# A change to a kernel

A Trainium2 kernel in raw Bass. Each change is traced through the code before it is run; then its result is given, and at the end why.

## The inputs

From the reference program:

~~~python
kernel_name = 'mk_hybrid_d1_jaxref_r4_8a3b77'
~~~

The reference program's inputs, by name, type and shape:

~~~text
L0_attn_a_x: float32 [8, 1024, 256]
L0_attn_a_Wq: float32 [256, 256]
L0_attn_a_Wk: float32 [256, 256]
L0_attn_a_Wv: float32 [256, 256]
L0_attn_a_Wo: float32 [256, 256]
L0_attn_b_maa_x: float32 [256]
L0_attn_b_maa_w: float32 [256]
L0_attn_b_maa_k: float32 [256]
L0_attn_b_maa_v: float32 [256]
L0_attn_b_maa_r: float32 [256]
L0_attn_b_maa_g: float32 [256]
L0_attn_b_maa_w1: float32 [256, 160]
L0_attn_b_maa_w2: float32 [5, 32, 256]
L0_attn_b_Wr: float32 [256, 256]
L0_attn_b_Wk: float32 [256, 256]
L0_attn_b_Wv: float32 [256, 256]
L0_attn_b_Wo: float32 [256, 256]
L0_attn_b_gate_w1: float32 [256, 64]
L0_attn_b_gate_w2: float32 [64, 256]
L0_attn_b_time_decay: float32 [256]
L0_attn_b_decay_w1: float32 [256, 64]
L0_attn_b_decay_w2: float32 [64, 256]
L0_attn_b_u: float32 [4, 64]
L0_attn_b_ln_g: float32 [256]
L0_attn_b_ln_b: float32 [256]
L0_ffn_w_gate: int32 [768, 256]
L0_ffn_w_up: int32 [768, 256]
L0_ffn_w_down: int32 [256, 768]
~~~

## The kernel

This version passes the check below. Parts that the changes do not touch are left out, as marked.

~~~python
import concourse.bass as bass
from concourse import mybir
from contextlib import ExitStack
NB, T, D = 8, 1024, 256
NT = T // 128
HALF = 512
NC = D // 128
NH, DH = 16, 16
HG = 4
NG = NH // HG
HID = 768
NM = HID // 128
DMIX, NMIX = 32, 5
DLOW = 64
WH = 64
NEG = -1.0e38
RING = 6
SPLIT_Q = [0, 0, 1, 1, 0, 2]
SPLIT_K = [0, 1, 0, 1, 2, 0]
# ... lines 20 to 25 stand in the diff
    out = []
    for i in range(NT):
        out.append((i, 0, min(HALF, 128 * (i + 1)), i))
        if i >= 4:
            out.append((i, HALF, 128 * (i + 1) - HALF, NT + i - 4))
    return out
# ... lines 32 to 65 stand in the diff
    add("lora", 4, "act")
    mixed = {0: [], 1: [("dech", 2, "act")], 2: [("gateh", 2, "act")], 3: [("w", 4, "act"), ("r", 4, "act")],
             4: [("g", 4, "act"), ("k", 4, "act"), ("vb", 4, "act")]}
    for n in range(NMIX):
        p.extend(("mix", 4 * n + i, "dve") for i in range(4))
        for m in mixed[n]:
            add(*m)
# ... lines 73 to 82 stand in the diff
NTH = {(kind, i): n for n, (kind, i, _) in enumerate(PLAN)}
_seen = {"act": 0, "dve": 0}
RANK = []
# ... lines 86 to 88 left out
def build(nc, x_in, w_at, cs, b_vec, b_mat, ffn_w, consts, out, stop_after=None):
# ... lines 90 to 93 left out
    with ctx:
        def sb(name, shape, dt=f32):
            return ctx.enter_context(nc.sbuf_tensor(name, shape, dt))
        sems = []
        def sem(name):
            s = ctx.enter_context(nc.semaphore(name))
            sems.append(s)
            return s
        xres = sb("xres", [128, NT, D])
        xT = sb("xT", [128, NC, 1 + T])
        attn = sb("attn", [128, NT, HG, 128])
# ... lines 105 to 111 stand in the diff
        bm = sb("bm", [128, NC, 4 * D])
        mw1 = sb("mw1", [128, NC, NMIX * DMIX])
# ... lines 114 to 116 left out
        lng = sb("lng", [128, 2, D])
        vec = sb("vec", [128, 8, NC])
# ... lines 119 to 125 stand in the diff
        stats = sb("stats", [128, NT, 6])
        mv = sb("mv", [128, NT, 2])
# ... lines 128 to 135 left out
        ARENA = 27 * 1024
        arena = sb("arena", [128, ARENA])
# ... lines 138 to 146 left out
        kst = take(8192, bf16).rearrange("p (h t) -> p h t", h=NH)
        ptf = take(6144)
        pt = ptf.rearrange("p (u h t) -> p u h t", u=3, h=HG)
        spl = ptf.bitcast(bf16).rearrange("p (m q s t) -> p m q s t", m=2, q=2, s=3)
        vp = take(4096).rearrange("p (i h d) -> p i h d", i=NT, h=NH)
        rden = take(1024).rearrange("p (f t) -> p f t", f=2)
        ta = [spare[:, 2 * k:2 * k + 2, :] for k in range(4)]
# ... lines 154 to 159 left out
        xx, zT = ct(xx_f), ct(xx_f)
        xxx_f = take(2048)
        xxx, kn = ct(xxx_f), xxx_f.rearrange("p (c n i) -> p c n i", c=NC, n=NT)
        lora_f = take(2048)
        lora, S = ct(lora_f), lora_f[:, 0:1024].rearrange("p (c n j) -> p c n j", c=NC, n=NT)
# ... lines 165 to 171 left out
        tot = ct(take(2048))
        vt = take(2048).rearrange("p (i n) -> p i n", i=NT)
# ... lines 174 to 176 left out
        PB = [ctx.enter_context(nc.psum_tensor(f"PB{i}", [128, 512], f32)) for i in range(8)]
# ... lines 178 to 180 left out
        filled = sem("psum_filled")
        act_emptied = sem("act_emptied")
        dve_emptied = sem("dve_emptied")
        x_loaded = [sem(f"x_loaded{i}") for i in (0, 1)]
        arena_set = sem("arena_set")
# ... lines 186 to 188 left out
        ln_rstd = [sem(f"ln_rstd{k}") for k in range(4)]
# ... lines 190 to 195 stand in the diff
        lo_done = sem("lo_done")
        parts_out = [sem(f"parts_out{m}") for m in (0, 1)]
        stacked = [sem(f"stacked{m}") for m in (0, 1)]
        aug_chain = sem("aug_chain")
# ... lines 200 to 205 stand in the diff
        xx_done = sem("xx_done")
# ... lines 207 to 216 left out
        s_chain = sem("s_chain")
# ... lines 218 to 225 left out
        def bank(kind, i):
            return PB[NTH[kind, i] % RING]
        def wait_filled(eng, kind, i):
            eng.wait_ge(filled, NTH[kind, i] + 1)
        def wait_emptied(eng, kind, i):
            n = NTH[kind, i]
            eng.wait_ge(emptied[PLAN[n][2]], RANK[n])
        def wait_bank(eng, kind, i):
            n = NTH[kind, i] - RING
            if n >= 0:
                eng.wait_ge(emptied[PLAN[n][2]], RANK[n])
        with nc.Block() as block:
            @block.sync
# ... lines 239 to 249 stand in the diff
                    load(bm[:, :, D * k:D * k + D], b_mat[k].rearrange("(c p) n -> p c n", p=128))
                load(mw1[:, :, :], b_mat[4].rearrange("(c p) n -> p c n", p=128))
# ... lines 252 to 257 left out
                load(low2[DLOW:128, 1, :], b_mat[9])
                load(vec[:, :, :], b_vec[0].rearrange("p (k c) -> p k c", c=NC))
# ... lines 260 to 274 stand in the diff
                pool.memset(mw2[:, :, :], 0.0).then_inc(s_zero, 1)
# ... lines 276 to 278 left out
                pool.memset(arena[:, 10000:10001], 0.0).then_inc(s_zero, 1)
                pool.memset(augf[:, :], 0.0).then_inc(s_zero, 1)
            @block.vector
            def _(dve):
                dve.wait_ge(s_w, 16 * NLOAD)
# ... lines 284 to 288 left out
                dve.tensor_copy(identb[:, :], ident[:, :]).then_inc(s_cast, 1)
        with nc.Fori(0, NB) as b:
            with nc.Block() as block:
                @block.sync
                def _(sp):
                    xv = x_in[bass.ds(b, 1), :, :].rearrange("a (i p) c -> p (a i) c", p=128)
                    ov = out[bass.ds(b, 1), :, :].rearrange("a (i p) c -> p (a i) c", p=128)
                    for f in (0, 1):
# ... lines 297 to 303 stand in the diff
                            for blk in range(6):
                                dst = (qst, kst)[q][DH * blk:DH * blk + DH, 8 * m:8 * m + 8, :]
                                part = (SPLIT_Q, SPLIT_K)[q][blk]
                                src = parts[m, q, part, :, :].rearrange("(h d) t -> d h t", d=DH)
                                sp.dma_start(dst, src).then_inc(stacked[m], 16)
                    for g in range(NG):
                        wait_emptied(sp, "aug", g)
                        for r in range(3):
                            sp.dma_start(qst[AUG + r:AUG + r + 1, HG * g:HG * g + HG, :],
                                         augT[32 * r:32 * r + 32, g % 2, :]).then_inc(aug_loaded[g], 16)
                    for f in (0, 1):
                        k = {1: 0, 2: 1, 3: 2}.get(stop_after, 3)
                        sp.wait_ge(resid[k], 2 * f + 2)
                        sp.dma_start(ov[:, 4 * f:4 * f + 4, :], xres[:, 4 * f:4 * f + 4, :]).then_inc(stored, 16)
                    sp.wait_ge(stored, 32)
                @block.gpsimd
                def _(pool):
                    pool.memset(vp[:, :, :, DH:2 * DH], 0.0).then_inc(arena_set, 1)
# ... lines 322 to 329 stand in the diff
                        pool.tensor_scalar(v, v, 1e-5, 1.0, ALU.add, ALU.mult).then_inc(ln_eps[k], 1)
                        pool.wait_ge(ln_eps[k], f + 1)
# ... lines 332 to 349 stand in the diff
                    ln_scale(2, 0)
# ... lines 351 to 372 left out
                    for l in range(LEVELS):
                        m = 1 << l
                        tm = wdec if l == 0 else tot[:, :, 1024 - 1024 // (m // 2) // 1:1024 - 1024 // m // 1 + 0]
                        for c in range(NC):
                            wait_filled(pool, "level", 4 * l + 2 * c + 1)
                            kv = kk[:, c, :].rearrange("p (n a m) -> p n a m", a=2, m=m)[:, :, 0, :]
# ... lines 379 to 382 left out
                    for n in range(4):
# ... lines 384 to 393 left out
                        pool.tensor_tensor(zh, zh, r, ALU.mult).then_inc(gn_chain, 1)
                        pool.wait_ge(gn_chain, 3 * n + 1)
                        pool.tensor_tensor(z, z, lng[:, 1:2, :].broadcast_to([128, 2, D]), ALU.add).then_inc(gn_chain, 1)
                        pool.wait_ge(gn_chain, 3 * n + 2)
                        pool.tensor_tensor(z, z, gt[:, 2 * n:2 * n + 2, :], ALU.mult).then_inc(gn_chain, 1)
                    ln_scale(3, 0)
# ... lines 400 to 407 stand in the diff
                                           ACT.Copy).then_inc(act_emptied, 1)
# ... lines 409 to 431 stand in the diff
                            j, f = UNITS[u]
                            n = HALF * (f + 1) - max(HALF * f, 128 * j)
                            U = g * len(UNITS) + u
                            wait_filled(act, "score", g * NPC + k)
# ... lines 436 to 442 stand in the diff
                        for f in (0, 1):
                            act.activation(attn[:, 4 * f:4 * f + 4, g, :],
# ... lines 445 to 452 stand in the diff
                            act.activation(tb[:, e % 2, :], bank(f"gu{k}", 2 * e)[:, :], ACT.Tanh,
# ... lines 454 to 505 left out
                def _(dve):
# ... lines 507 to 517 left out
                    def residual(kind, n, s, scale=None):
# ... lines 519 to 525 left out
                        dve.wait_ge(dve_emptied, RANK[NTH[kind, n]])
# ... lines 527 to 532 left out
                    for f in (0, 1):
                        dve.wait_ge(x_loaded[f], 16)
# ... lines 535 to 577 stand in the diff
                        dve.wait_ge(aug_chain, 6 * g + 1)
                        dve.tensor_scalar(aug[:, 0, :, :], mg[:, :, 0:8], -1.0, None, ALU.mult).then_inc(aug_chain, 1)
                        dve.wait_ge(aug_chain, 6 * g + 2)
                        dve.scalar_tensor_tensor(out=af, in0=mg[:, :, 0:8], scalar=-1.0, in1=aug[:, 0, :, :],
                                                 op0=ALU.mult, op1=ALU.subtract).then_inc(aug_chain, 1)
# ... lines 583 to 585 left out
                        dve.tensor_tensor(af, af, aug[:, 1, :, :], ALU.subtract).then_inc(aug_chain, 1)
                        dve.wait_ge(aug_chain, 6 * g + 5)
                        dve.tensor_copy(aug[:, 2, :, :], af).then_inc(aug_chain, 1)
                        wait_filled(dve, "aug", g)
# ... lines 590 to 599 stand in the diff
                        def down(n):
                            residual(f"dn{k}", n, k, 0.5 * S8 * S8 * S8)
                        for e in range(2 * NM):
# ... lines 603 to 605 left out
                            dve.scalar_tensor_tensor(out=u, in0=tb[:, e % 2, :], scalar=1.0,
                                                     in1=bank(f"gu{k}", 2 * e)[:, :], op0=ALU.add,
                                                     op1=ALU.mult).then_inc(dve_emptied, 1)
# ... lines 609 to 653 left out
                    for l in range(LEVELS):
                        m = 1 << l
                        tm = wdec if l == 0 else tot[:, :, 1024 - 1024 // (m // 2):1024 - 1024 // m]
                        for c in range(NC):
                            for q in (0, 1):
# ... lines 659 to 663 left out
                                dve.copy_predicated(a, mk, bank("level", n)[:, :].rearrange("p (a b m) -> p a b m", a=8, m=m)
                                                    ).then_inc(dve_emptied, 1)
                            for h in (0, 1):
# ... lines 667 to 669 left out
                                if l:
# ... lines 671 to 693 stand in the diff
                        if n >= 2:
                            dve.wait_ge(gn_chain, 3 * (n - 2) + 1)
                        ps = bank("y", n)[:, :].rearrange("p (a j) -> p a j", j=WH)
                        for a in range(8):
                            dve.bn_stats(gst[:, a, :], ps[:, a, :]).then_inc(gn_stat, 1)
# ... lines 699 to 703 left out
                        dve.tensor_tensor(z.rearrange("p i (h j) -> p i h j", j=WH),
                                          bank("y", n)[:, :].rearrange("p (i h j) -> p i h j", i=2, j=WH),
                                          gmv[:, n % 2, :, 0:1].rearrange("p (i h) a -> p i h a", i=2).broadcast_to([128, 2, 4, WH]),
                                          ALU.subtract).then_inc(dve_emptied, 1)
                        dve.wait_ge(dve_emptied, RANK[NTH["y", n]])
                        dve.tensor_tensor(z, z, lng[:, 0:1, :].broadcast_to([128, 2, D]), ALU.mult).then_inc(gn_lng, 1)
                    for n in range(4):
                        residual("ob", n, 2)
                    ffn(3, 1)
# ... lines 713 to 720 stand in the diff
                                i = 4 * f + j
                                pe.wait_ge(ln_out[k], i + 1)
                                last = pe.transpose(bank(f"ln{k}", n)[:, 128 * j:128 * j + 128],
                                                    xn[:, i, 128 * c:128 * c + 128], ident[:, :])
                            last.then_inc(filled, 1)
                    def xcols(c, f):
# ... lines 727 to 749 stand in the diff
                        h, (i, s0, n, col) = g * HG + k // len(PIECES), PIECES[k % len(PIECES)]
                        wait_bank(pe, "max", g * NPC + k)
                        ps = bank("max", g * NPC + k)
# ... lines 753 to 758 left out
                    def score_item(g, k):
# ... lines 760 to 764 left out
                        ps = bank("score", g * NPC + k)
# ... lines 766 to 770 left out
                        last.then_inc(filled, 1)
                    def pv(g, u):
# ... lines 773 to 775 left out
                        U = g * len(UNITS) + u
# ... lines 777 to 805 stand in the diff
                                    pv(s - 1, (k - LAG) // HG - 2)
# ... lines 807 to 809 left out
                        if s < NG:
                            pe.wait_ge(aug_chain, 6 * s + 6)
# ... lines 812 to 822 stand in the diff
                                last = mm(bank("o", n)[:, D * a:D * a + D], attn[:, 2 * n + a, g, :], wo[:, g, :],
                                          start=(g == 0), stop=(g == NG - 1))
                        last.then_inc(filled, 1)
                    def ffn(k):
                        def down(n):
# ... lines 828 to 830 left out
                            for a in (0, 1):
                                for m in range(NM):
                                    i = 2 * n + a
# ... lines 834 to 843 stand in the diff
                                    last = mm(bank(f"gu{k}", 2 * NM * f + e)[:, :],
                                              wgu[:, c, HID * r + 128 * m:HID * r + 128 * m + 128], xcols(c, f),
                                              start=(c == 0), stop=(c == NC - 1))
                                last.then_inc(filled, 1)
# ... lines 848 to 916 left out
                    for n in range(8):
# ... lines 918 to 920 left out
                        for a in (0, 1):
                            ch = 2 * q + a
# ... lines 923 to 926 left out
                    for l in range(LEVELS):
                        m = 1 << l
                        for c in range(NC):
                            for q in (0, 1):
# ... lines 931 to 935 left out
                                for a in range(4):
                                    ch = 4 * q + a
# ... lines 938 to 940 left out
                                last.then_inc(filled, 1)
                    for n in range(4):
# ... lines 943 to 945 left out
                        for a in range(4):
                            ch = 4 * (n % 2) + a
# ... lines 948 to 967 stand in the diff
                                c, h = hd // 2, hd % 2
                                o = bank("y", n)[:, D * a + WH * hd:D * a + WH * hd + WH]
                                last = mm(o, A[:, c, ch, h, :], vt[:, ch, WH * hd:WH * hd + WH], start=True, stop=(ch == 0))
# ... lines 971 to 993 stand in the diff
STOP = None
def kernel(**inputs):
    import numpy as np
# ... lines 997 to 1006 stand in the diff
# ... lines 1007 to 1013 left out
    cos = np.concatenate([np.cos(ang)] * 2, 1).T
    sin = np.concatenate([-np.sin(ang), np.sin(ang)], 1).T
# ... lines 1016 to 1023 stand in the diff
        t = np.array([2 * m * b + m + r for b in range(64 // m) for r in range(m)])[None, :]
        masks.append((p // (2 * m) == t // (2 * m)) & (p % (2 * m) < m))
    arrays["ci"] = np.concatenate(masks + [p == q], 1).astype(np.int32)
    arrays = {"in_" + k: np.ascontiguousarray(v) for k, v in arrays.items()}
# ... lines 1028 to 1034 stand in the diff
    return run(nc, [arrays], core_ids=[0]).results[0]["out"]
~~~

## The check

Each version is built for the chip and then run in the instruction-level simulator with its race detector on. The run must end, and the outputs must be finite and agree with the reference within bounds. A version can fail by a data race, a semaphore race, a deadlock, NaN or inf, wrong values, a read of memory that it has not written, or a refusal by the build. The simulator fills memory that was never written with NaN and refuses most reads of bytes that still belong to an earlier tile.

## Change 1, to the kernel above

~~~diff
--- before.py
+++ after.py
@@ -20,6 +20,7 @@
 AUG = DH * 6
 MIX_ORDER = [0, 4, 3, 1, 2]
 LEVELS = 7
+ROTATE = [16 * (i // 16) + (i + 8) % 16 for i in range(32)]
 def score_units():
     return [(j, f) for j in range(NT) for f in (0, 1) if 128 * j < HALF * (f + 1)]
 def max_pieces():
@@ -32,34 +33,37 @@
 UNITS = score_units()
 PIECES = max_pieces()
 NPC = len(PIECES) * HG
-LAG = 6
+KV_ORDER = [0, 2, 1, 3]
+QK_AT = [6, 12, 20, 28]
+LAG = 9
 def psum_plan():
     p = []
     def add(kind, n, who):
         p.extend((kind, i, who) for i in range(n))
     def ffn(k):
-        add(f"ln{k}", 4, "act")
+        add(f"ln{k}", 2, "act")
         for f in (0, 1):
             for e in range(2 * NM):
+                if f == 0 and e == 4:
+                    p.extend((f"ln{k}", i, "act") for i in (2, 3))
                 p.append((f"gu{k}", 2 * NM * f + e, "dve"))
                 if f == 1 and e in (3, 7):
                     p.append((f"dn{k}", e // 4, "dve"))
         p.extend((f"dn{k}", i, "dve") for i in (2, 3))
-    add("ln0", 4, "act")
-    add("qk", 16, "dve")
+    for f in (0, 1):
+        p.extend(("ln0", 2 * f + i, "act") for i in (0, 1))
+        p.extend(("qk", 2 * f + i, "dve") for i in (0, 1))
+    add("v", 4, "act")
     for s in range(NG + 1):
         for k in range(NPC + LAG):
             if s < NG and k < NPC:
                 p.append(("max", s * NPC + k, "dve"))
-            if s == 0 and k < 24 and k % 6 == 5:
-                p.append(("v", k // 6, "act"))
-            if s >= 2 and k == 5:
-                p.extend(("den", 2 * (s - 2) + f, "dve") for f in (0, 1))
+            if s == 0 and k in QK_AT:
+                p.append(("qk", 4 + QK_AT.index(k), "dve"))
             if s >= 1 and k >= LAG:
                 p.append(("score", (s - 1) * NPC + k - LAG, "act"))
         if s < NG:
             p.append(("aug", s, "dve"))
-    p.extend(("den", 2 * (NG - 1) + f, "dve") for f in (0, 1))
     add("o", 4, "dve")
     ffn(1)
     add("ln2", 4, "act")
@@ -73,10 +77,11 @@
     add("diag", 8, "dve")
     add("level", LEVELS * 4, "dve")
     add("kt", 4, "act")
-    add("kv", 4, "dve")
+    p.extend(("kv", n, "dve") for n in KV_ORDER)
     add("y", 4, "dve")
-    add("zt", 4, "act")
-    add("ob", 4, "dve")
+    for f in (0, 1):
+        p.extend(("zt", 2 * f + i, "act") for i in (0, 1))
+        p.extend(("ob", 2 * f + i, "dve") for i in (0, 1))
     ffn(3)
     return p
 PLAN = psum_plan()
@@ -105,7 +110,7 @@
         xn = attn[:, :, :, :].rearrange("p i g t -> p i (g t)")[:, :, 0:D]
         spare = attn[:, :, :, :].rearrange("p i g t -> p i (g t)")[:, :, D:2 * D]
         rope = sb("rope", [128, 2, T])
-        wqkv = sb("wqkv", [128, NC, 5 * D])
+        wqkv = sb("wqkv", [128, NC, 3 * D])
         wo = sb("wo", [128, NG, D])
         wgu = sb("wgu", [128, NC, 2 * HID])
         wd = sb("wd", [128, NM, D])
@@ -119,7 +124,8 @@
         ident = sb("ident", [128, 128])
         identb = sb("identb", [128, 128], bf16)
         causal = sb("causal", [128, 2, 128], bf16)
-        denrow = sb("denrow", [128, 128])
+        sumT = sb("sumT", [128, 2, HALF])
+        recip = sb("recip", [128, 2, HALF // 32])
         lmask = sb("lmask", [128, LEVELS, 64], i32)
         dmask = sb("dmask", [128, 128], i32)
         half_neg = sb("half_neg", [128, 8])
@@ -190,6 +196,7 @@
         ln_out = [sem(f"ln_out{k}") for k in range(4)]
         resid = [sem(f"resid{k}") for k in range(4)]
         roped = sem("roped")
+        rot_chain = sem("rot_chain")
         hi_done = sem("hi_done")
         rem_done = sem("rem_done")
         mid_done = sem("mid_done")
@@ -200,6 +207,7 @@
         aug_loaded = [sem(f"aug_loaded{g}") for g in range(NG)]
         pv_units = sem("pv_units")
         pv_copied = sem("pv_copied")
+        den_chain = sem("den_chain")
         attn_normed = sem("attn_normed")
         tanh_done = [sem("tanh_done1"), sem("tanh_done3")]
         gate_done = [sem("gate_done1"), sem("gate_done3")]
@@ -239,11 +247,11 @@
             def _(sp):
                 def load(dst, src):
                     sp.dma_start(dst, src).then_inc(s_w, 16)
-                for k, w in enumerate(w_at[0:5]):
+                for k, w in enumerate(w_at[0:3]):
                     load(wqkv[:, :, D * k:D * k + D], w.rearrange("(c p) n -> p c n", p=128))
                 sp.wait_ge(s_zero, 7)
                 for h in range(NH):
-                    load(wo[32 * (h % HG):32 * (h % HG) + DH, h // HG, :], w_at[5][DH * h:DH * h + DH, :])
+                    load(wo[32 * (h % HG):32 * (h % HG) + DH, h // HG, :], w_at[3][DH * h:DH * h + DH, :])
                 load(rope[:, 0, :], cs[0])
                 load(rope[:, 1, :], cs[1])
                 for k in range(4):
@@ -260,15 +268,14 @@
                 for k in range(2):
                     load(lng[:, k, :], b_vec[1 + k].partition_broadcast(128))
                 load(ident[:, :], consts[0][:, 0:128])
-                load(denrow[:, :], consts[0][:, 128:256])
-                load(arena[:, 8192:8448], consts[0][:, 256:512])
+                load(arena[:, 8192:8448], consts[0][:, 128:384])
                 load(lmask[:, :, :], consts[1][:, 0:448].rearrange("p (l t) -> p l t", l=LEVELS))
                 load(dmask[:, :], consts[1][:, 448:576])
                 ai = arena[:, :].bitcast(i32)
                 load(ai[:, 0:1536].rearrange("p (c n) -> p c n", c=NC), ffn_w[0].rearrange("(c p) n -> p c n", p=128))
                 load(ai[:, 1536:3072].rearrange("p (c n) -> p c n", c=NC), ffn_w[1].rearrange("(c p) n -> p c n", p=128))
                 load(ai[:, 3072:4608].rearrange("p (m n) -> p m n", m=NM), ffn_w[2].rearrange("(m p) n -> p m n", p=128))
-            NLOAD = 5 + NH + 2 + 4 + 1 + NMIX + 4 + 1 + 2 + 5 + 3
+            NLOAD = 3 + NH + 2 + 4 + 1 + NMIX + 4 + 1 + 2 + 4 + 3
             @block.gpsimd
             def _(pool):
                 pool.memset(wo[:, :, :], 0.0).then_inc(s_zero, 1)
@@ -297,7 +304,7 @@
                         sp.dma_start(xres[:, 4 * f:4 * f + 4, :], xv[:, 4 * f:4 * f + 4, :]).then_inc(x_loaded[f], 16)
                     for m in (0, 1):
                         for q in (0, 1):
-                            sp.wait_ge(lo_done, 2 * (2 * m + q) + 2)
+                            sp.wait_ge(lo_done, 4 * m + 3 + q)
                             sp.dma_start(parts[m, q, :, :, :].rearrange("s p t -> p s t"),
                                          spl[:, m, q, :, :]).then_inc(parts_out[m], 16)
                             sp.wait_ge(parts_out[m], 16 * q + 16)
@@ -322,8 +329,6 @@
                     pool.wait_ge(arena_set, 1)
                     pool.memset(vp[:, :, :, DH:DH + 1], 1.0).then_inc(arena_set, 1)
                     pool.wait_ge(arena_set, 2)
-                    pool.memset(kst[AUG:AUG + 3, :, :], 1.0).then_inc(arena_set, 1)
-                    pool.wait_ge(arena_set, 3)
                     def ln_scale(k, f):
                         pool.wait_ge(ln_aggr[k], 4 * f + 4)
                         v = mv[:, 4 * f:4 * f + 4, 1:2].rearrange("p i a -> p (i a)")
@@ -332,18 +337,33 @@
                         pool.tensor_tensor(rstd[:, 4 * f:4 * f + 4], v, half_neg[:, 0:4], ALU.pow).then_inc(ln_rstd[k], 1)
                     ln_scale(0, 0)
                     ln_scale(0, 1)
-                    for e in range(8):
-                        m, q, f = e // 4, e // 2 % 2, e % 2
+                    def low(e):
+                        m, f, q = e // 4, e // 2 % 2, e % 2
                         pool.wait_ge(mid_done, e + 1)
                         cols = slice(HALF * f, HALF * f + HALF)
                         pool.tensor_tensor(spl[:, m, q, 2, cols].rearrange("p (a n) -> p a n", a=2), ta[e % 2],
                                            spl[:, m, q, 1, cols].rearrange("p (a n) -> p a n", a=2),
                                            ALU.subtract).then_inc(lo_done, 1)
+                    for e in range(8):
+                        m, f, q = e // 4, e // 2 % 2, e % 2
+                        pool.wait_ge(hi_done, e + 1)
+                        pool.tensor_tensor(ta[e % 2], ta[e % 2],
+                                           spl[:, m, q, 0, HALF * f:HALF * f + HALF].rearrange("p (a n) -> p a n", a=2),
+                                           ALU.subtract).then_inc(rem_done, 1)
+                        if e % 4:
+                            low(e - 1)
+                        if e == 3:
+                            low(3)
+                            pool.wait_ge(lo_done, 4)
+                            pool.memset(kst[AUG:AUG + 3, :, :], 1.0).then_inc(arena_set, 1)
+                            pool.wait_ge(arena_set, 3)
+                    low(7)
                     for n in range(2 * NG):
                         g, f = n // 2, n % 2
-                        wait_emptied(pool, "den", n)
+                        pool.wait_ge(den_chain, 8 * g + 7 + f)
+                        pool.wait_ge(pv_copied, n + 1)
                         a = attn[:, 4 * f:4 * f + 4, g, :]
-                        pool.tensor_tensor(a, a, rden[:, f, :].rearrange("p (i t) -> p i t", i=4),
+                        pool.tensor_tensor(a, a, sumT[:, f, :].rearrange("p (i t) -> p i t", i=4),
                                            ALU.mult).then_inc(attn_normed, 1)
                     ln_scale(1, 0)
                     ln_scale(1, 1)
@@ -400,8 +420,8 @@
                     ln_scale(3, 1)
                 @block.scalar
                 def _(act):
-                    def copy_xT(k):
-                        for n in range(4):
+                    def copy_xT(k, ns=range(4)):
+                        for n in ns:
                             f, c = n // 2, n % 2
                             wait_filled(act, f"ln{k}", n)
                             act.activation(xT[:, c, 1 + HALF * f:1 + HALF * f + HALF], bank(f"ln{k}", n)[:, :],
@@ -409,23 +429,30 @@
                     copy_xT(0)
                     def mid(e):
                         act.wait_ge(rem_done, e + 1)
-                        m, q, f = e // 4, e // 2 % 2, e % 2
+                        m, f, q = e // 4, e // 2 % 2, e % 2
                         act.activation(spl[:, m, q, 1, HALF * f:HALF * f + HALF].rearrange("p (a n) -> p a n", a=2),
                                        ta[e % 2], ACT.Copy).then_inc(mid_done, 1)
-                    for e in range(8):
-                        m, q, f = e // 4, e // 2 % 2, e % 2
+                    def high(e):
+                        m, f, q = e // 4, e // 2 % 2, e % 2
                         act.wait_ge(roped, e + 1)
                         act.activation(spl[:, m, q, 0, HALF * f:HALF * f + HALF].rearrange("p (a n) -> p a n", a=2),
                                        ta[e % 2], ACT.Copy).then_inc(hi_done, 1)
-                        if e:
+                        if e % 4:
                             mid(e - 1)
-                    mid(7)
-                    act.wait_ge(arena_set, 2)
-                    for n in range(4):
+                    def v_out(n):
                         wait_filled(act, "v", n)
                         act.activation(vp[:, 2 * n:2 * n + 2, :, 0:DH],
                                        bank("v", n)[:, :].rearrange("p (i h d) -> p i h d", i=2, h=NH),
                                        ACT.Copy).then_inc(act_emptied, 1)
+                    act.wait_ge(arena_set, 2)
+                    for e in range(4):
+                        high(e)
+                    mid(3)
+                    for n in range(4):
+                        v_out(n)
+                    for e in range(4, 8):
+                        high(e)
+                    mid(7)
                     for g in range(NG):
                         for k in range(NPC):
                             u, h = k // HG, k % HG
@@ -436,7 +463,8 @@
                             if h == 0 and U >= 3:
                                 act.wait_ge(pv_units, U - 2)
                             if U == 0 and h == 0:
-                                act.wait_ge(stacked[1], 2 * 6 * 16)
+                                act.wait_ge(parts_out[0], 32)
+                                act.wait_ge(parts_out[1], 32)
                             act.activation(pt[:, U % 3, h, 0:n], bank("score", g * NPC + k)[:, 0:n], ACT.Exp,
                                            scale=DH ** -0.5).then_inc(act_emptied, 1)
                         act.wait_ge(pv_units, (g + 1) * len(UNITS))
@@ -445,8 +473,10 @@
                                            PB[6 + f][:, :].rearrange("p (i t) -> p i t", i=4),
                                            ACT.Copy).then_inc(pv_copied, 1)
                     def ffn(k, s):
-                        copy_xT(k)
+                        copy_xT(k, (0, 1))
                         for e in range(2 * NM):
+                            if e == 2:
+                                copy_xT(k, (2, 3))
                             wait_filled(act, f"gu{k}", 2 * e)
                             if e >= 2:
                                 act.wait_ge(gate_done[s], e - 1)
@@ -535,43 +565,54 @@
                         for i in range(4 * f, 4 * f + 4):
                             ln_tile(0, i)
                         ln_half(0, f)
-                    def rem(e):
-                        m, q, f = e // 4, e // 2 % 2, e % 2
-                        dve.wait_ge(hi_done, e + 1)
-                        dve.tensor_tensor(ta[e % 2], ta[e % 2],
-                                          spl[:, m, q, 0, HALF * f:HALF * f + HALF].rearrange("p (a n) -> p a n", a=2),
-                                          ALU.subtract).then_inc(rem_done, 1)
-                    for e in range(8):
-                        f = e % 2
+                    def rotary(e):
+                        f = e // 2 % 2
+                        ps = bank("qk", e)[:, :].rearrange("p (a n) -> p a n", a=2)
+                        cos, sin = (rope[:, r, HALF * f:HALF * f + HALF].rearrange("p (a n) -> p a n", a=2) for r in (0, 1))
+                        main, turned = ta[e % 2], ta[2 + e % 2]
                         if e >= 2:
                             dve.wait_ge(lo_done, e - 1)
-                        for r in (0, 1):
-                            wait_filled(dve, "qk", 2 * e + r)
-                            dve.tensor_tensor(ta[2 * r + e % 2],
-                                              bank("qk", 2 * e + r)[:, :].rearrange("p (a n) -> p a n", a=2),
-                                              rope[:, r, HALF * f:HALF * f + HALF].rearrange("p (a n) -> p a n", a=2),
-                                              ALU.mult).then_inc(dve_emptied, 1)
-                        dve.wait_ge(dve_emptied, RANK[NTH["qk", 2 * e + 1]])
-                        dve.tensor_tensor(ta[e % 2], ta[e % 2], ta[2 + e % 2], ALU.add).then_inc(roped, 1)
-                        if e:
-                            rem(e - 1)
-                    rem(7)
+                        wait_filled(dve, "qk", e)
+                        dve.stream_shuffle(turned, ps, ROTATE).then_inc(rot_chain, 1)
+                        dve.tensor_tensor(main, ps, cos, ALU.mult).then_inc(dve_emptied, 1)
+                        dve.wait_ge(rot_chain, 2 * e + 1)
+                        dve.tensor_tensor(turned, turned, sin, ALU.mult).then_inc(rot_chain, 1)
+                        wait_emptied(dve, "qk", e)
+                        dve.wait_ge(rot_chain, 2 * e + 2)
+                        dve.tensor_tensor(main, main, turned, ALU.add).then_inc(roped, 1)
+                    for e in range(4):
+                        rotary(e)
                     def max_piece(g, k):
                         h, (i, s0, n, col) = k // len(PIECES), PIECES[k % len(PIECES)]
                         wait_filled(dve, "max", g * NPC + k)
                         dve.reduce_max(mxp[:, g % 2, h, col:col + 1], bank("max", g * NPC + k)[:, 0:n],
                                        axis=AX.X).then_inc(dve_emptied, 1)
-                    def den(n):
-                        wait_filled(dve, "den", n)
-                        if n >= 2:
-                            dve.wait_ge(attn_normed, n - 1)
-                        dve.reciprocal(rden[:, n % 2, :], bank("den", n)[:, :]).then_inc(dve_emptied, 1)
+                    def den(g, step):
+                        for f in (0, 1):
+                            if step == 0:
+                                dve.wait_ge(pv_units, (g + 1) * len(UNITS))
+                                if g:
+                                    dve.wait_ge(attn_normed, 2 * g)
+                                last = dve.transpose(sumT[:, f, :], PB[6 + f][:, :])
+                            else:
+                                dve.wait_ge(den_chain, 8 * g + 2 * step - 1 + f)
+                            blocks = sumT[:, f, :].rearrange("p (a n) -> p a n", n=32)
+                            one = recip[:, f, :].rearrange("p (a n) -> p a n", n=1)
+                            wide = rden[:, f, :].rearrange("p (a n) -> p a n", n=32)
+                            if step == 1:
+                                last = dve.reciprocal(one, blocks[:, :, DH:DH + 1])
+                            if step == 2:
+                                last = dve.tensor_copy(wide, one.broadcast_to([128, HALF // 32, 32]))
+                            if step == 3:
+                                last = dve.transpose(sumT[:, f, :], rden[:, f, :])
+                            last.then_inc(den_chain, 1)
                     for g in range(NG):
                         for k in range(NPC):
                             max_piece(g, k)
-                            if g >= 2 and k == 5:
-                                den(2 * (g - 2))
-                                den(2 * (g - 2) + 1)
+                            if g == 0 and k in QK_AT:
+                                rotary(4 + QK_AT.index(k))
+                            if g >= 2 and 2 <= k < 6:
+                                den(g - 2, k - 2)
                         dve.wait_ge(dve_emptied, RANK[NTH["max", g * NPC + NPC - 1]])
                         mg, af = mxp[:, g % 2, :, :], augf[:, :].rearrange("p (h i) -> p h i", h=HG)
                         dve.tensor_tensor(mg[:, :, 4:8], mg[:, :, 4:8], mg[:, :, 8:12], ALU.max).then_inc(aug_chain, 1)
@@ -590,10 +631,9 @@
                         if g >= 2:
                             dve.wait_ge(aug_loaded[g - 2], 48)
                         dve.tensor_copy(augT[:, g % 2, :], bank("aug", g)[0:96, 0:64].bitcast(bf16)).then_inc(dve_emptied, 1)
-                    den(2 * (NG - 2))
-                    den(2 * (NG - 2) + 1)
-                    den(2 * (NG - 1))
-                    den(2 * (NG - 1) + 1)
+                    for g in (NG - 2, NG - 1):
+                        for step in range(4):
+                            den(g, step)
                     for n in range(4):
                         residual("o", n, 0)
                     def ffn(k, s):
@@ -671,23 +711,18 @@
                                     dve.wait_ge(q_updated, 4 * (l - 1) + 2 * c + h + 1)
                                 dve.tensor_tensor(qv, qv, w, ALU.mult).then_inc(q_updated, 1)
                     dve.wait_ge(s_zeroed, 1)
-                    steps = 0
-                    for c in range(NC):
-                        for ch in range(NT - 1):
+                    for ch in range(NT - 1):
+                        for c in range(NC):
                             n = 2 * c + ch // 4
-                            if ch % 4 == 0:
-                                wait_filled(dve, "kv", n)
-                            last = None
-                            for h in (0, 1):
-                                p = slice(64 * h, 64 * h + 64)
-                                kv = bank("kv", n)[p, 128 * (ch % 4) + 64 * h:128 * (ch % 4) + 64 * h + 64]
-                                last = dve.scalar_tensor_tensor(out=S[p, c, ch + 1, :], in0=S[p, c, ch, :],
-                                                                scalar=tot[p, c, 1008 + ch:1009 + ch], in1=kv,
-                                                                op0=ALU.mult, op1=ALU.add)
-                                last.then_inc(s_chain, 1)
-                            steps += 2
-                            dve.wait_ge(s_chain, steps)
+                            wait_filled(dve, "kv", n)
+                            if ch:
+                                dve.wait_ge(s_chain, 2 * (ch - 1) + c + 1)
+                            kv = bank("kv", n)[:, WH * (ch % 4):WH * (ch % 4) + WH]
+                            dve.scalar_tensor_tensor(out=S[:, c, ch + 1, :], in0=S[:, c, ch, :],
+                                                     scalar=tot[:, c, 1008 + ch:1009 + ch], in1=kv,
+                                                     op0=ALU.mult, op1=ALU.add).then_inc(s_chain, 1)
                             if ch in (3, NT - 2):
+                                dve.wait_ge(s_chain, 2 * ch + c + 1)
                                 dve.engine_nop().then_inc(dve_emptied, 1)
                     for n in range(4):
                         wait_filled(dve, "y", n)
@@ -713,8 +748,8 @@
                 @block.tensor
                 def _(pe):
                     mm = pe.matmul
-                    def transpose_x(k):
-                        for n in range(4):
+                    def transpose_x(k, ns=range(4)):
+                        for n in ns:
                             f, c = n // 2, n % 2
                             wait_bank(pe, f"ln{k}", n)
                             for j in range(4):
@@ -727,23 +762,20 @@
                         return xT[:, c, 1 + HALF * f:1 + HALF * f + HALF]
                     def xtile(c, i):
                         return xT[:, c, 1 + 128 * i:1 + 128 * i + 128]
-                    transpose_x(0)
-                    for e in range(8):
-                        m, q, f = e // 4, e // 2 % 2, e % 2
+                    def qk_item(e):
+                        m, f, q = e // 4, e // 2 % 2, e % 2
                         wait_emptied(pe, "ln0", 2 * f + 1)
-                        for r in (0, 1):
-                            n = 2 * e + r
-                            wait_bank(pe, "qk", n)
-                            w0 = D * (2 * q + r) + 128 * m
-                            for c in range(NC):
-                                last = mm(bank("qk", n)[:, :], wqkv[:, c, w0:w0 + 128], xcols(c, f),
-                                          start=(c == 0), stop=(c == NC - 1))
-                            last.then_inc(filled, 1)
+                        wait_bank(pe, "qk", e)
+                        w0 = D * q + 128 * m
+                        for c in range(NC):
+                            last = mm(bank("qk", e)[:, :], wqkv[:, c, w0:w0 + 128], xcols(c, f),
+                                      start=(c == 0), stop=(c == NC - 1))
+                        last.then_inc(filled, 1)
                     def v_item(n):
                         wait_bank(pe, "v", n)
                         for a in (0, 1):
                             for c in range(NC):
-                                last = mm(bank("v", n)[:, D * a:D * a + D], xtile(c, 2 * n + a), wqkv[:, c, 4 * D:5 * D],
+                                last = mm(bank("v", n)[:, D * a:D * a + D], xtile(c, 2 * n + a), wqkv[:, c, 2 * D:3 * D],
                                           start=(c == 0), stop=(c == NC - 1))
                         last.then_inc(filled, 1)
                     def max_item(g, k):
@@ -777,29 +809,28 @@
                         wait_emptied(pe, "score", g * NPC + HG * u + HG - 1)
                         if j == 0 and g:
                             pe.wait_ge(pv_copied, 2 * g)
+                            pe.wait_ge(den_chain, 8 * (g - 1) + 2)
                         for h in range(HG):
                             last = mm(PB[6 + f][32 * h:32 * h + 32, t0 - HALF * f:HALF], vp[:, j, g * HG + h, :],
                                       pt[:, U % 3, h, 0:n], start=(j == 0), stop=(j == 4 * f + 3))
                         last.then_inc(pv_units, 1)
-                    def den_item(n):
-                        pe.wait_ge(pv_copied, n + 1)
-                        wait_bank(pe, "den", n)
-                        mm(bank("den", n)[:, :].rearrange("p (i t) -> p i t", i=4), denrow[:, :],
-                           attn[:, 4 * (n % 2):4 * (n % 2) + 4, n // 2, :], start=True, stop=True).then_inc(filled, 1)
-                    pe.wait_ge(arena_set, 3)
+                    for f in (0, 1):
+                        transpose_x(0, (2 * f, 2 * f + 1))
+                        qk_item(2 * f)
+                        qk_item(2 * f + 1)
+                    for n in range(4):
+                        v_item(n)
                     for s in range(NG + 1):
                         if s in (0, 2):
                             pe.wait_ge(stacked[s // 2], 2 * 6 * 16)
-                        if s >= 1:
-                            pe.wait_ge(aug_loaded[s - 1], 48)
                         for k in range(NPC + LAG):
                             if s < NG and k < NPC:
                                 max_item(s, k)
-                            if s == 0 and k < 24 and k % 6 == 5:
-                                v_item(k // 6)
-                            if s >= 2 and k == 5:
-                                den_item(2 * (s - 2))
-                                den_item(2 * (s - 2) + 1)
+                            if s == 0 and k in QK_AT:
+                                qk_item(4 + QK_AT.index(k))
+                            if s >= 1 and k == LAG:
+                                pe.wait_ge(aug_loaded[s - 1], 48)
+                                pe.wait_ge(arena_set, 3)
                             if s >= 1 and k >= LAG:
                                 score_item(s - 1, k - LAG)
                                 if (k - LAG) % HG == HG - 1 and (k - LAG) // HG >= 2:
@@ -812,11 +843,8 @@
                             wait_bank(pe, "aug", s)
                             pe.transpose(bank("aug", s)[0:96, 0:64].bitcast(bf16),
                                          aug[:, :, :, :].rearrange("p r h i -> p (r h i)"), identb[:, :]).then_inc(filled, 1)
-                    den_item(2 * (NG - 1))
-                    den_item(2 * (NG - 1) + 1)
-                    for n in range(4):
-                        if n == 0:
-                            pe.wait_ge(attn_normed, 2 * NG)
+                    for n in range(4):
+                        pe.wait_ge(attn_normed, 2 * NG - 1 + n // 2)
                         wait_bank(pe, "o", n)
                         for a in (0, 1):
                             for g in range(NG):
@@ -834,10 +862,12 @@
                                     last = mm(bank(f"dn{k}", n)[:, D * a:D * a + D], hT[:, m, 128 * i:128 * i + 128],
                                               wd[:, m, :], start=(m == 0), stop=(m == NM - 1))
                             last.then_inc(filled, 1)
-                        transpose_x(k)
+                        transpose_x(k, (0, 1))
                         for f in (0, 1):
                             wait_emptied(pe, f"ln{k}", 2 * f + 1)
                             for e in range(2 * NM):
+                                if f == 0 and e == 4:
+                                    transpose_x(k, (2, 3))
                                 m, r = e // 2, e % 2
                                 wait_bank(pe, f"gu{k}", 2 * NM * f + e)
                                 for c in range(NC):
@@ -948,20 +978,22 @@
                             last = pe.transpose(bank("kt", n)[:, 128 * a:128 * a + 128], kk[:, c, 128 * ch:128 * ch + 128],
                                                 ident[:, :])
                         last.then_inc(filled, 1)
-                    for n in range(4):
+                    for n in KV_ORDER:
                         c = n // 2
                         wait_emptied(pe, "kt", n)
                         wait_bank(pe, "kv", n)
                         for a in range(4 if n % 2 == 0 else 3):
                             ch = 4 * (n % 2) + a
-                            last = mm(bank("kv", n)[:, 128 * a:128 * a + 128], kn[:, c, ch, :],
-                                      vt[:, ch, 128 * c:128 * c + 128], start=True, stop=True)
+                            for h in (0, 1):
+                                last = mm(bank("kv", n)[64 * h:64 * h + 64, WH * a:WH * a + WH],
+                                          kn[:, c, ch, 64 * h:64 * h + 64], vt[:, ch, 128 * c + WH * h:128 * c + WH * h + WH],
+                                          start=True, stop=True)
                         last.then_inc(filled, 1)
                     wait_emptied(pe, "level", LEVELS * 4 - 1)
                     pe.wait_ge(q_updated, 4 * LEVELS)
-                    wait_emptied(pe, "kv", 3)
                     for n in range(4):
                         wait_bank(pe, "y", n)
+                        pe.wait_ge(s_chain, 2 * (2 * n + 1))
                         for a in (0, 1):
                             ch = 2 * n + a
                             for hd in range(4):
@@ -971,23 +1003,24 @@
                                 if ch:
                                     last = mm(o, qd[:, c, h, 128 * ch:128 * ch + 128], S[:, c, ch, :], start=False, stop=True)
                         last.then_inc(filled, 1)
-                    for n in range(4):
-                        f, c = n // 2, n % 2
+                    for f in (0, 1):
                         pe.wait_ge(gn_chain, 6 * f + 6)
-                        wait_bank(pe, "zt", n)
-                        for j in range(4):
-                            last = pe.transpose(bank("zt", n)[:, 128 * j:128 * j + 128],
-                                                xn[:, 4 * f + j, 128 * c:128 * c + 128], ident[:, :])
-                        last.then_inc(filled, 1)
-                    for n in range(4):
-                        wait_emptied(pe, "zt", 2 * (n // 2) + 1)
-                        wait_bank(pe, "ob", n)
-                        for a in (0, 1):
-                            i = 2 * n + a
-                            for c in range(NC):
-                                last = mm(bank("ob", n)[:, D * a:D * a + D], zT[:, c, 128 * i:128 * i + 128],
-                                          bm[:, c, 3 * D:4 * D], start=(c == 0), stop=(c == NC - 1))
-                        last.then_inc(filled, 1)
+                        for c in range(NC):
+                            n = 2 * f + c
+                            wait_bank(pe, "zt", n)
+                            for j in range(4):
+                                last = pe.transpose(bank("zt", n)[:, 128 * j:128 * j + 128],
+                                                    xn[:, 4 * f + j, 128 * c:128 * c + 128], ident[:, :])
+                            last.then_inc(filled, 1)
+                        wait_emptied(pe, "zt", 2 * f + 1)
+                        for n in (2 * f, 2 * f + 1):
+                            wait_bank(pe, "ob", n)
+                            for a in (0, 1):
+                                i = 2 * n + a
+                                for c in range(NC):
+                                    last = mm(bank("ob", n)[:, D * a:D * a + D], zT[:, c, 128 * i:128 * i + 128],
+                                              bm[:, c, 3 * D:4 * D], start=(c == 0), stop=(c == NC - 1))
+                            last.then_inc(filled, 1)
                     ffn(3)
             nc.sync.sem_clear(range(sems[3].num, sems[-1].num + 1))
             nc.all_engine_barrier()
@@ -997,10 +1030,9 @@
     import concourse.bacc as bacc
     from concourse.bass_utils import run_bass_kernel_spmd as run
     g = {k: np.asarray(v) for k, v in inputs.items()}
-    rot = np.array([DH * h + (d + DH // 2) % DH for h in range(NH) for d in range(DH)])
     arrays = {"x": g["L0_attn_a_x"]}
     wq, wk = g["L0_attn_a_Wq"], g["L0_attn_a_Wk"]
-    for name, w in (("wq", wq), ("wqr", wq[rot]), ("wk", wk), ("wkr", wk[rot]), ("wv", g["L0_attn_a_Wv"]), ("wo", g["L0_attn_a_Wo"])):
+    for name, w in (("wq", wq), ("wk", wk), ("wv", g["L0_attn_a_Wv"]), ("wo", g["L0_attn_a_Wo"])):
         arrays[name] = w.T
     for name in ("Wr", "Wk", "Wv", "Wo", "maa_w1", "maa_w2", "gate_w1", "gate_w2", "decay_w1", "decay_w2"):
         arrays["b_" + name] = g["L0_attn_b_" + name]
@@ -1016,8 +1048,7 @@
     arrays["cos"] = np.tile(cos, (128 // DH, 1)).astype(np.float32)
     arrays["sin"] = np.tile(sin, (128 // DH, 1)).astype(np.float32)
     p, q = np.arange(128)[:, None], np.arange(128)[None, :]
-    den = (p == 32 * (q // 32) + DH)
-    arrays["cf"] = np.concatenate([p == q, den, np.where(q > p, NEG, 0), np.where(q < p, NEG, 0)], 1).astype(np.float32)
+    arrays["cf"] = np.concatenate([p == q, np.where(q > p, NEG, 0), np.where(q < p, NEG, 0)], 1).astype(np.float32)
     masks = []
     for l in range(LEVELS):
         m = 1 << l
@@ -1028,7 +1059,7 @@
     nc = bacc.Bacc("TRN2", target_bir_lowering=False, num_devices=1)
     d = {k: nc.dram_tensor(k, v.shape, mybir.dt.from_np(v.dtype), kind="ExternalInput").ap() for k, v in arrays.items()}
     out = nc.dram_tensor("out", (NB, T, D), mybir.dt.float32, kind="ExternalOutput").ap()
-    build(nc, d["in_x"], [d["in_" + k] for k in ("wq", "wqr", "wk", "wkr", "wv", "wo")], [d["in_cos"], d["in_sin"]],
+    build(nc, d["in_x"], [d["in_" + k] for k in ("wq", "wk", "wv", "wo")], [d["in_cos"], d["in_sin"]],
           [d["in_vec"], d["in_ln_g"], d["in_ln_b"]],
           [d["in_b_" + k] for k in ("Wr", "Wk", "Wv", "Wo", "maa_w1", "maa_w2", "gate_w1", "gate_w2", "decay_w1", "decay_w2")],
           [d["in_f_" + k] for k in ("w_gate", "w_up", "w_down")], [d["in_cf"], d["in_ci"]], out, STOP)
~~~

### Trace

1. Hunks in order.
- `ROTATE`, `KV_ORDER`, `QK_AT`, `LAG` 6 to 9: new constants.
- `psum_plan`: ln0/qk interleaved, qk 16 to 8 items, v moved early, den items removed, kv reordered, zt/ob interleaved, ffn ln items split.
- Buffers: `wqkv` 3D wide, `denrow` out, `sumT`, `recip` in; semaphores `rot_chain`, `den_chain`.
- Loads: three weights, `consts[0]` columns, `NLOAD`.
- Sync: `lo_done` wait becomes `4 * m + 3 + q`.
- Pool: takes `rem`, `low`, the later `kst` memset; normalises `attn` with `sumT`.
- Act: `high`, `mid`, `v_out` order; `pt` guard on `parts_out`; split `copy_xT`.
- DVE: `rotary` on a qk bank; `den` on `PB[6 + f]`; new S chain.
- PE: `qk_item`, `den_chain` wait in `pv`, moved `aug_loaded` wait, kv quadrants, `s_chain` wait, zt/ob order.
- Host: rotated weights and den mask removed.

2. `NLOAD`. Old: 5+16+2+4+1+5+4+1+2+5+3 = 48; new: 45. Removed: two weights and `denrow`, 3 loads. The counts agree. `cf` is now 384 columns, and `128:384` is the two causal masks. `w_at[3]` is `wo`.

3. Plan ranks for the opening. Items: ln0 0,1 (n=0,1), qk0,1 (2,3), ln0 2,3 (4,5), qk2,3 (6,7), v0..3 (8..11), max from 12. v0 (n=8) waits on n=2 = qk0 emptied by DVE; v3 on n=5 = ln0 3, Act. Act runs `copy_xT(0)` first and needs filled for n=0,1,4,5; PE reaches n=5 needing only Act's ln0 1. max0 (n=12) waits qk2, max2 waits v0; `v_out` follows `mid(3)`. DVE order matches the plan: rotary 0..3, then max pieces with rotary 4..7 at k = 6, 12, 20, 28. No cycle here.

4. Split chain counts. e maps to (m, f, q); `lo_done` counts e+1. (m,q) needs e = 4m+q and 4m+2+q, so 4m+3+q: 3, 4, 7, 8, as written. Pool order: rem0, rem1, low0, rem2, low1, rem3, low2, low3, memset, rem4, rem5, low4, ... low6, low7. Is there a cycle? rem2 needs high2, which needs rotary2, which waits `lo_done >= 1`; low0 precedes rem2. Act: high1, mid0, high2; low0 needs mid0, which needs rem0. For m=1: rotary5 waits `lo_done >= 4`; rotary6 waits 5 = low4, behind rem5, which needs only high5 and rotary5. The chain advances. Reuse of `ta[e % 2]` at e waits low(e-2), its last reader; `turned` is covered through `roped`, `hi_done`, `lo_done`.

5. `rotary` on the qk bank. The shuffle reads `ps`, then `tensor_tensor(main, ps, cos)` increments `dve_emptied`. Is the shuffle's read covered when PE refills the bank? Both run on DVE; the Trainium skill's page "PSUM — Partial Sum Buffer" states that the VectorE queue is strict FIFO, so the read of the later instruction follows the shuffle's. The value: out[i] = in[16*(i//16) + (i+8)%16], the same map as the removed `rot`. Whether the shuffle accepts a PSUM source with a 2×256 pattern: the Trainium skill lists a 1× rate for it from PSUM, so it is legal in kind.

6. `pt` over `spl`. The guard is now `parts_out[0]`, `parts_out[1] >= 32`: the DMAs that read `spl` are complete. The stacking DMAs read DRAM `parts` only. Closed by those two waits.

7. `kst[AUG:AUG + 3]` memset. It now follows `lo_done >= 4`; scores wait `arena_set >= 3` at s=1, k=LAG. `max_item` at s=0 has lost the old `arena_set >= 3` wait; the rows it reads are in lines left out, so this is not decided. `aug_loaded[s-1]` is waited before the first score of group s-1.

8. `den` step 0 against Act on banks 6 and 7. The Act lines: `act.wait_ge(pv_units, (g + 1) * len(UNITS))`, then `act.activation(attn[...], PB[6 + f][:, :]..., ACT.Copy).then_inc(pv_copied, 1)`. The DVE lines: `dve.wait_ge(pv_units, (g + 1) * len(UNITS))`, `attn_normed >= 2 * g`, then `dve.transpose(sumT[:, f, :], PB[6 + f][:, :])`. UNITS has 4 + 8 = 12 entries. Both engines read all 128 partitions of the same bank. Does any wait order the transpose with Act's copy for the same g?
- g=0: placed at DVE group 2, k=2. Waits: `pv_units >= 12` only. Act waits the same 12. Indirect order: DVE has just waited for max(2,2) filled. PE issued before it the last pv of group 0, aug1, and max(2,0..2). In s=1 the plan ends with max items up to k=47, scores to k=56, then aug1. max(2,0..2) wait banks six items back: scores 45, 46, 47 of group 0 (aug1 waits score 42... max(2,2) is item +4 after score 47, so six back is score 45). All these Act increments precede Act's `pv_units` wait, hence precede its copy. `pv_copied >= 2g` is waited by PE only at pv(1,0), later in s=2. No order exists.
- g=1: `attn_normed >= 2` implies `pv_copied >= 2`, group 0's copies only. Group 1's copies are counts 3 and 4.
- g=3: `pv_units >= 48` releases Act and DVE together; `attn_normed >= 6` covers `pv_copied` up to 6, while these copies are 7 and 8. Both begin with f=0, bank 6.
The old `den_item` carried `pe.wait_ge(pv_copied, n + 1)` and read SBUF `attn`; that wait left with it. The Trainium skill's page "PSUM — Partial Sum Buffer" states that ScalarE and VectorE reading one bank and quadrant at once raises a collision, reads against reads included. The pair is unordered on every schedule, first at g=0.

9. The rest of `den`. Counts per g: steps 0..3 give 8g+1..8g+8; step s waits 8g+2s-1+f, the previous step's f. Pool waits 8g+7+f and `pv_copied`. PE waits `8 * (g - 1) + 2` before overwriting the banks. Column DH of each 32-block after the transpose holds partition 32h+16, the ones column of `vp`. Step 3 overwrites `sumT` after step 1's read through the chain. For g≥1, `rden` rewrite follows step 0 and 1, which follow `attn_normed`. No cycle: pv(1,0) comes at s=2, k=9+11=20, after DVE's k=2.

10. S chain and kv. `s_chain` totals 14; y n waits 2, 6, 10, 14, and needs S up to ch=2n+1, written at count 2(2n+1). DVE empties kv at ch=3: n=0, 2, then ch=6: 1, 3, matching `KV_ORDER`. y0's bank is six back, kt2; y2 waits kv0. kv matmuls use `start=True` in separate quadrants with no accumulation.

11. ffn split. ln k 2,3 sit at f=0, e=4; Act copies them at its e=2, before gu 4. Act order in the plan lines left out is not checked; the printed order holds without a cycle.

12. Weighing. The unordered ScalarE and VectorE reads of `PB[6]` and `PB[7]` in step 8 are certain in structure and come in the first batch, group 0. The shuffle read in step 5 comes earlier but is covered. A build refusal of the PSUM-source shuffle or transpose is less likely. The forecast is a PSUM bank conflict reported as a data race.

Verdict before the run: it fails with a data race (chance of passing: 22 in 100).

### Result

The version failed with a data race.

~~~text
PsumBankConflict: PSUM bank conflict (core 0): DVE READ(PB6) and the earlier Activation READ(PB6) both use PSUM bank 6, partitions 0-31, and nothing orders them: the earlier instruction is Activation instruction #73 and engine DVE is only synchronized with Activation instructions through #72.
Prior Instruction I-617 : ACT Activation wait:S[pv_units]>=12 out=[dt.float32@attn_set:[[4096, 128], [512, 4], [1, 128]]] in=[dt.float32@PB6_set:[[512, 128], [1, 512]], 0, 1, 0] func=ActivationFunctionType.Copy  update:S[pv_copied]++1
Current Instruction I-1460 : DVE StreamTranspose wait:S[pv_units]>=12 out=[dt.float32@sumT_set:[[1024, 128], [1, 512]]] in=[dt.float32@PB6_set:[[512, 128], [1, 512]]]  update:S[den_chain]++1
~~~

## Trying a fix

Step 8 found this fault. Activation's copy I-617 and DVE's StreamTranspose I-1460 both read PB6 after only `S[pv_units]>=12`, at group 0. Each transpose must wait for Activation's copy of its bank, counted by `pv_copied` as `2 * g + f + 1`; that copy already follows `pv_units`.

~~~diff
--- before.py
+++ after.py
@@ -591,5 +591,5 @@
                         for f in (0, 1):
                             if step == 0:
-                                dve.wait_ge(pv_units, (g + 1) * len(UNITS))
+                                dve.wait_ge(pv_copied, 2 * g + f + 1)
                                 if g:
                                     dve.wait_ge(attn_normed, 2 * g)
~~~

Both transposes now follow the copy of the same bank, and through it the last `pv`, for all four groups. Activation's copy waits on nothing from `den`, and the first `den` precedes the PE wait on `den_chain` for group 1, so no cycle appears. The shuffle's PSUM read raised no report before this point. The later state chain, quadrant matmuls and split feed-forward order may still hide a second fault, but their printed counts agree, so passing is likelier. Chance of passing: 77 in 100.

The patched version passed the check.

The run confirms that waiting for the copy of the same bank orders both engines' reads of banks 6 and 7 in the simulator; the patched version was not run on a chip. It cures the fault with no more order than the two reads need. Each transpose gives up its overlap with the copy of its own bank, while the second copy may still overlap the first transpose. The try's "waits on nothing from `den`" holds only for group 0: a later group's copy waits for its `pv` units, and PE issues those behind `pe.wait_ge(den_chain, 8 * (g - 1) + 2)`. Those counts are the transposes of the group before, which DVE issues earlier, so there is still no cycle.

## Why change 1 failed

The Trainium skill's page "PSUM — Partial Sum Buffer" gives the rule: ScalarE and VectorE must not use one bank and quadrant at once, reads against reads included. On a chip an overlap raises a collision error and readers mostly get wrong data. Before the change, `den_item` waited for `pv_copied` and read `attn` in SBUF, and DVE's reciprocal read only the bank that it filled.

The trace in hindsight. Step 8 decided it, with the right pair and bank. Its "scores 45, 46, 47" is false: max(2,0..2) wait on scores 43, 44 and 45, as its own parenthesis half shows. Its "only at pv(1,0)" is false: `j == 0` also holds for unit 1, so pv(1,1) waits too. Step 3's "needing only Act's ln0 1" omits PE's own `pe.wait_ge(ln_out[k], i + 1)` before each transpose. Step 10's "separate quadrants" holds only between the two values of `h`: the matmuls of one `h` write the same two quadrants, in disjoint columns, and nothing accumulates there. None of these changes the finding.

The shuffle's bank read of step 5 stands unchanged in the patched version and is not reported; the shuffle and the transpose with a PSUM source built. That settles the simulator only. Step 7 rested on left-out `max_item` lines and step 11 on left-out Act lines; the patched version keeps both, and neither is reported.

To carry over. When a change adds a VectorE reader to a PSUM bank that ScalarE already reads, check that a wait, or a chain of waits through other engines, orders the two readers wherever they share a quadrant; a shared wait on the producer's semaphore does not order them, and two reads of one bank and quadrant collide when they overlap in time.
